# A change to a kernel

A Trainium2 kernel in raw Bass. Each change is traced through the code before it is run; then its result is given, and at the end why.

## The inputs

From the reference program:

~~~python
kernel_name = 'mk_cond_resid_d2_seqx_r2_7e80f1'
_drawn_inputs = setup_inputs
def setup_inputs(seed: int=0):
    np.random.seed(seed)
    _w = jnp.asarray
    def _rec_inputs():
        import jax
        import jax.numpy as jnp
        _rk = jax.random.key(seed)
        x = -7.109e-05 + 0.9999 * jax.random.normal(jax.random.fold_in(_rk, 1), (64, 128, 2048), jnp.float32)
        _lenS = 128 - jax.random.randint(jax.random.fold_in(_rk, 7), (64,), 0, max(1, 128 // 4) + 1, jnp.int32)
        _lenS2 = 128 - jax.random.randint(jax.random.fold_in(_rk, 8), (64,), 0, max(1, 128 // 4) + 1, jnp.int32)
        itok_B_0_15 = jax.random.randint(jax.random.fold_in(_rk, 11), (64,), 0, 16, jnp.int32)
        itok_B_4_50 = jax.random.randint(jax.random.fold_in(_rk, 12), (64,), 4, 51, jnp.int32)
        return (x, itok_B_0_15, itok_B_4_50)
    x, itok_B_0_15, itok_B_4_50 = _rec_inputs()
    def _L0_cond_setup():
        import jax, jax.numpy as jnp
        import numpy as np
        NUM_CONDITIONS = 16
        IN_CH = 128
        OUT_CH = 128
        B = 64
        T = 2048
        key = jax.random.key(seed)
        k_x, k_w, k_c = jax.random.split(key, 3)
        x = jax.random.normal(k_x, (B, IN_CH, T), dtype=jnp.float32)
        bound = float(np.sqrt(6.0 / IN_CH))
        weights = jax.random.uniform(k_w, (NUM_CONDITIONS, IN_CH, OUT_CH), dtype=jnp.float32, minval=-bound, maxval=bound)
        condition = jax.random.randint(k_c, (B,), 0, NUM_CONDITIONS, dtype=jnp.int64)
        return {'x': x, 'weights': weights, 'condition': condition}
    _L0_cond_all = _L0_cond_setup()
    _L0_cond_in = {k: v for k, v in _L0_cond_all.items() if k in ('weights',)}
    del _L0_cond_all
    def _L1_cond_setup():
        import jax, jax.numpy as jnp
        import numpy as np
        RANK = 16
        ALPHA = 16.0
        SCALING = ALPHA / RANK
        key = jax.random.key(seed)
        k1, k2, k3, k4 = jax.random.split(key, 4)
        batch, n_tok, d_in, d_out, n_adapters, rank = (8, 1024, 2048, 2048, 64, RANK)
        x = jax.random.normal(k1, (batch, n_tok, d_in), dtype=jnp.float32)
        A = jax.random.normal(k2, (n_adapters, d_out, rank), dtype=jnp.float32) * 0.02
        B = jax.random.normal(k3, (n_adapters, rank, d_in), dtype=jnp.float32)
        adapter_ids = jax.random.randint(k4, (batch,), 0, n_adapters, dtype=jnp.int32)
        return {'x': x, 'A': A, 'B': B, 'adapter_ids': adapter_ids}
    _L1_cond_all = _L1_cond_setup()
    _L1_cond_in = {k: v for k, v in _L1_cond_all.items() if k in ('A', 'B')}
    del _L1_cond_all
    return {'x': x, 'itok_B_0_15': itok_B_0_15, 'itok_B_4_50': itok_B_4_50, 'L0_cond_weights': _L0_cond_in['weights'], 'L1_cond_A': _L1_cond_in['A'], 'L1_cond_B': _L1_cond_in['B']}
def setup_inputs(seed=0):
    import zlib
    import numpy as np
    out = dict(_drawn_inputs(seed))
    spreads = {}
    factors = {}
    for name, (base, spread) in spreads.items():
        noise = np.random.default_rng([zlib.crc32(name.encode()), seed]).standard_normal(out[name].shape)
        drawn = base * np.exp(spread * noise) if base else spread * noise
        out[name] = jnp.asarray(drawn.astype(out[name].dtype))
    for name, factor in factors.items():
        out[name] = (out[name] * factor).astype(out[name].dtype)
    return out
~~~

## The kernel

This version passes the check below.

~~~python
from contextlib import ExitStack
import concourse.bass as bass
from concourse import mybir
F32 = mybir.dt.float32
F32R = mybir.dt.float32r
I32 = mybir.dt.int32
ALU = mybir.AluOpType
AX = mybir.AxisListType
P = 128
BATCHES, CHANNELS, TIME = 64, 128, 2048
CONDITIONS = 16
RANK = 16
HL = 2 * RANK
UNIT = 512
UNITS = TIME // UNIT
CHUNKS = UNIT // P
BLOCK = 32
STRIDE = TIME // BLOCK
BODY = 4
TURNS = BATCHES // BODY
SLOTS = BODY * UNITS
AHEAD = 2
BEHIND = UNITS
B_FOLD = TIME // 256
A_PARTS = 4
A_BLOCKS = STRIDE // A_PARTS
def live(count):
    return not (isinstance(count, int) and count <= 0)
def cond_lora_residual(nc, x, cond_ids, adapter_ids, weights, lora_a, lora_b, out):
    a_dram = lora_a.rearrange("n (p j) r -> n p (j r)", j=STRIDE)
    b_dram = lora_b.rearrange("n r (h f) -> n (r h) f", h=B_FOLD)
    with ExitStack() as ctx:
        def sbuf(name, shape, dtype=F32):
            return ctx.enter_context(nc.sbuf_tensor(name, shape, dtype))
        def psum(name):
            return ctx.enter_context(nc.psum_tensor(name, [P, UNIT], F32))
        def sem(name):
            return ctx.enter_context(nc.semaphore(name))
        ident = sbuf("ident", [P, P])
        m_all = sbuf("m_all", [P, CONDITIONS, P])
        ids = sbuf("ids", [1, 2, BATCHES], I32)
        x_in = [sbuf(f"x_in{k}", [P, TIME]) for k in range(BODY)]
        x_out = [sbuf(f"x_out{k}", [P, TIME]) for k in range(BODY)]
        a_raw = [sbuf(f"a_raw{i}", [P, STRIDE, RANK]) for i in range(2)]
        b_raw = [sbuf(f"b_raw{k}", [P, TIME // B_FOLD]) for k in range(BODY)]
        xt_hi = [sbuf(f"xt_hi{u}", [P, UNIT], F32R) for u in range(UNITS)]
        xt_lo = [sbuf(f"xt_lo{u}", [P, UNIT], F32R) for u in range(UNITS)]
        a_hl = [sbuf(f"a_hl{i}", [P, STRIDE, HL], F32R) for i in range(2)]
        at_part = [sbuf(f"at_part{i}", [P, A_BLOCKS, BLOCK]) for i in range(2)]
        at = [sbuf(f"at{i}", [P, TIME], F32R) for i in range(2)]
        bt = [sbuf(f"bt{i}", [P, UNITS * CHUNKS, HL], F32R) for i in range(2)]
        m_sel = [sbuf(f"m_sel{i}", [P, P]) for i in range(2)]
        y_t = sbuf("y_t", [P, P])
        y_rows = [sbuf(f"y_rows{i}", [P, P]) for i in range(2)]
        g = [sbuf(f"g{i}", [P, P], F32R) for i in range(2)]
        t_bank = [psum(f"t_bank{i}") for i in range(2)]
        f_bank = [psum(f"f_bank{i}") for i in range(2)]
        y_bank = [psum(f"y_bank{i}") for i in range(2)]
        small = psum("small")
        e_ps = small[:, 0:P]
        g_ps = small[:, P:2 * P]
        b_ps = psum("b_bank")[:, 0:2 * P]
        ids_in = sem("ids_in")
        w_in = sem("w_in")
        x0_loaded = [sem(f"x0_loaded{u}") for u in range(UNITS)]
        x_loaded = [sem(f"x_loaded{k}") for k in range(BODY)]
        a_loaded = [sem(f"a_loaded{i}") for i in range(2)]
        b_loaded = [sem(f"b_loaded{k}") for k in range(BODY)]
        stored = [sem(f"stored{k}") for k in range(BODY)]
        ident_zeroed = sem("ident_zeroed")
        zeroed = sem("zeroed")
        ident_made = sem("ident_made")
        consts_made = sem("consts_made")
        t_done = sem("t_done")
        hi_done = sem("hi_done")
        lo_done = sem("lo_done")
        y_done = sem("y_done")
        f_done = sem("f_done")
        evacuated = sem("evacuated")
        m_picked = sem("m_picked")
        y_copied = sem("y_copied")
        e_done = sem("e_done")
        rows_copied = sem("rows_copied")
        g_done = sem("g_done")
        g_rounded = sem("g_rounded")
        g_split = sem("g_split")
        a_rounded = sem("a_rounded")
        a_split = sem("a_split")
        b_turned = sem("b_turned")
        b_rounded = sem("b_rounded")
        b_split = sem("b_split")
        a_turned = sem("a_turned")
        at_made = sem("at_made")
        block = ctx.enter_context(nc.Block())
        @block.sync
        def _(sp):
            def load_x(q, k):
                sp.dma_start(x_in[k][:], x[BODY * q + k]).then_inc(x_loaded[k], 16)
            def load_a(k, adapter):
                for copy in range(2):
                    at_partition = 2 * BLOCK * (k % 2) + BLOCK * copy
                    sp.dma_start(a_raw[k // 2][at_partition:at_partition + BLOCK].rearrange("p j r -> p (j r)"),
                                 a_dram[adapter]).then_inc(a_loaded[k // 2], 16)
            def load_b(k, adapter):
                sp.dma_start(b_raw[k][:], b_dram[adapter]).then_inc(b_loaded[k], 16)
            def adapter_of(batch):
                return sp.value_load(ids[0:1, 1, bass.ds(batch, 1)], min_val=0,
                                     max_val=lora_a.shape[0] - 1)
            sp.dma_start(ids[0:1, 0, :], cond_ids).then_inc(ids_in, 16)
            sp.dma_start(ids[0:1, 1, :], adapter_ids).then_inc(ids_in, 16)
            for u in range(UNITS):
                sp.dma_start(x_in[0][:, UNIT * u:UNIT * (u + 1)],
                             x[0, :, UNIT * u:UNIT * (u + 1)]).then_inc(x0_loaded[u], 16)
                if u == 1:
                    sp.wait_ge(ids_in, 32)
                    adapter = adapter_of(0)
                    load_b(0, adapter)
            load_x(0, 1)
            load_a(0, adapter)
            adapter = adapter_of(1)
            load_b(1, adapter)
            load_a(1, adapter)
            sp.dma_start(m_all[:], weights.rearrange("m c d -> c m d")).then_inc(w_in, 16)
            load_x(0, 2)
            for k in (2, 3):
                adapter = adapter_of(k)
                load_b(k, adapter)
                load_a(k, adapter)
            def turn(q, last):
                for k in range(BODY):
                    b = BODY * q + k
                    if not last:
                        adapter = adapter_of(b + BODY)
                        sp.wait_ge(a_split, b + 1 if k % 2 else b + 2)
                        load_a(k, adapter)
                        sp.wait_ge(b_turned, b + 1)
                        load_b(k, adapter)
                    if not last or k == 0:
                        if live(UNITS * b):
                            sp.wait_ge(f_done, UNITS * b)
                        if k == 0:
                            load_x(q, BODY - 1)
                        else:
                            load_x(q + 1, k - 1)
                    if live(b):
                        sp.wait_ge(evacuated, UNITS * b)
                        sp.dma_start(out[b - 1], x_out[(k - 1) % BODY][:]).then_inc(stored[(k - 1) % BODY], 16)
            turn(0, False)
            with sp.Fori(1, TURNS - 1) as q:
                turn(q, False)
            turn(TURNS - 1, True)
            for u in range(UNITS):
                sp.wait_ge(evacuated, UNITS * (BATCHES - 1) + u + 1)
                sp.dma_start(out[BATCHES - 1, :, UNIT * u:UNIT * (u + 1)],
                             x_out[BODY - 1][:, UNIT * u:UNIT * (u + 1)]).then_inc(stored[BODY - 1], 16)
            for k in range(BODY):
                sp.wait_ge(stored[k], 16 * (TURNS if k < BODY - 1 else TURNS - 1 + UNITS))
        @block.gpsimd
        def _(pool):
            nc.gpsimd.memset(ident[:], 0.0).then_inc(ident_zeroed, 1)
            pool.wait_ge(ident_zeroed, 1)
            nc.gpsimd.affine_select(out=ident[:], in_=ident[:], compare_op=ALU.not_equal, fill=1.0, base=0,
                                    pattern=[[-1, P]], channel_multiplier=1).then_inc(ident_made, 1)
            def split_a(k, n):
                js = slice(STRIDE // 2 * (k % 2), STRIDE // 2 * (k % 2 + 1))
                raw, part = a_raw[k // 2][:, js, :], a_hl[k // 2][:, js, :]
                nc.gpsimd.tensor_copy(part[:, :, 0:RANK], raw).then_inc(a_rounded, 1)
                pool.wait_ge(a_rounded, n + 1)
                nc.gpsimd.tensor_tensor(part[:, :, RANK:HL], raw, part[:, :, 0:RANK], ALU.subtract).then_inc(a_split, 1)
            pool.wait_ge(a_loaded[0], 64)
            split_a(0, 0)
            split_a(1, 1)
            pool.wait_ge(ids_in, 32)
            pool.wait_ge(consts_made, 1)
            def turn(q, last):
                for k in range(BODY):
                    b = BODY * q + k
                    if live(UNITS * (b - 1)):
                        pool.wait_ge(f_done, UNITS * (b - 1))
                    ka, qa = (k + 2) % BODY, q + (k + 2) // BODY
                    more = not last or k < BODY - 2
                    if more and k % 2 == 0:
                        pool.wait_ge(a_loaded[ka // 2], 64 * (qa + 1))
                        if live(2 * b):
                            pool.wait_ge(a_turned, 2 * b)
                    cond = pool.value_load(ids[0:1, 0, bass.ds(b, 1)], min_val=0, max_val=CONDITIONS - 1)
                    nc.gpsimd.tensor_copy(m_sel[k % 2][:], m_all[:, cond, :]).then_inc(m_picked, 1)
                    if more:
                        split_a(ka, b + 2)
            turn(0, False)
            with pool.Fori(1, TURNS - 1) as q:
                turn(q, False)
            turn(TURNS - 1, True)
        @block.scalar
        def _(act):
            def round_unit(s, u):
                i = (u + AHEAD) % UNITS
                act.wait_ge(t_done, s + AHEAD + 1)
                if live(s + AHEAD + 1 - UNITS):
                    act.wait_ge(y_done, s + AHEAD + 1 - UNITS)
                nc.scalar.copy(xt_hi[i][:], t_bank[u % 2][:]).then_inc(hi_done, 1)
            def evacuate(k, u, count):
                act.wait_ge(f_done, count)
                nc.scalar.copy(x_out[k][:, UNIT * u:UNIT * (u + 1)], f_bank[u % 2][:]).then_inc(evacuated, 1)
            def place_at(k, part):
                first = A_BLOCKS * (2 * (k % 2) + part)
                to = at[k // 2][:].rearrange("m (p j) -> m j p", j=STRIDE)[:, first:first + A_BLOCKS, :]
                nc.scalar.copy(to, at_part[part][:]).then_inc(at_made, 1)
            round_unit(-2, UNITS - 2)
            round_unit(-1, UNITS - 1)
            for part in range(2):
                act.wait_ge(a_turned, part + 1)
                place_at(0, part)
            def turn(q, first, last):
                for k in range(BODY):
                    b = BODY * q + k
                    for u in range(UNITS):
                        s = SLOTS * q + UNITS * k + u
                        if not (last and UNITS * k + u + AHEAD >= SLOTS):
                            round_unit(s, u)
                        f = (UNITS * k + u - BEHIND - 1) % SLOTS
                        if not (first and UNITS * k + u < BEHIND + 1):
                            if f % UNITS == 0:
                                used = q if UNITS * k + u >= BEHIND + 1 else q - 1
                                if live(used):
                                    act.wait_ge(stored[f // UNITS], 16 * used)
                            evacuate(f // UNITS, f % UNITS, s - BEHIND)
                        if u in (2, 3) and not (last and k == BODY - 1):
                            act.wait_ge(a_turned, 2 * b + 1 + u)
                            if u == 2 and k % 2 and live(UNITS * (b - 1)):
                                act.wait_ge(f_done, UNITS * (b - 1))
                            place_at((k + 1) % BODY, u - 2)
            turn(0, True, False)
            with act.Fori(1, TURNS - 1) as q:
                turn(q, False, False)
            turn(TURNS - 1, False, True)
            for n in range(UNITS * BATCHES - BEHIND - 1, UNITS * BATCHES):
                if n % UNITS == 0:
                    act.wait_ge(stored[BODY - 1], 16 * (TURNS - 1))
                evacuate(n % SLOTS // UNITS, n % UNITS, n + 1)
        @block.vector
        def _(dve):
            def rest_of_unit(s, u):
                i = (u + AHEAD) % UNITS
                dve.wait_ge(hi_done, s + AHEAD + 1)
                nc.vector.tensor_tensor(xt_lo[i][:], t_bank[u % 2][:], xt_hi[i][:], ALU.subtract).then_inc(lo_done, 1)
            def split_b(k, b):
                part = bt[k % 2][:].rearrange("p (h f) c -> p h f c", h=B_FOLD)
                hi, lo = part[:, :, :, 0:RANK], part[:, :, :, RANK:HL]
                turned = b_ps.rearrange("p (f r h) -> p h f r", f=2, h=B_FOLD)
                dve.wait_ge(b_turned, b + 1)
                if live(UNITS * (b - 1)):
                    dve.wait_ge(y_done, UNITS * (b - 1))
                nc.vector.tensor_copy(hi, turned).then_inc(b_rounded, 1)
                dve.wait_ge(b_rounded, b + 1)
                nc.vector.tensor_tensor(lo, turned, hi, ALU.subtract).then_inc(b_split, 1)
            def turn_a(k, part):
                first = A_BLOCKS * (2 * (k % 2) + part)
                nc.vector.transpose(at_part[part][:], a_hl[k // 2][:, first:first + A_BLOCKS, :].bitcast(F32)).then_inc(a_turned, 1)
            def copy_y(k, b):
                dve.wait_ge(y_done, UNITS * b)
                nc.vector.tensor_copy(y_t[0:HL, :], y_bank[(k - 1) % 2][0:HL, 0:P]).then_inc(y_copied, 1)
            def make_rows(k, b):
                i = (k - 1) % 2
                dve.wait_ge(e_done, b)
                halves = e_ps[:, 0:HL].rearrange("c (n h r) -> c n r h", n=1, h=2).to_broadcast([P, 4, RANK, 2])
                rows = y_rows[i][:, 4 * RANK * i:4 * RANK * (i + 1)].rearrange("c (n r) -> c n r", r=RANK)
                nc.vector.tensor_reduce(rows, halves, AX.X, ALU.add).then_inc(rows_copied, 1)
            def make_g(k, b):
                i = (k - 1) % 2
                dve.wait_ge(g_done, b)
                if live(UNITS * (b - 2)):
                    dve.wait_ge(f_done, UNITS * (b - 2))
                nc.vector.tensor_copy(g[i][:], g_ps).then_inc(g_rounded, 1)
                dve.wait_ge(g_rounded, b)
                lo = slice(4 * RANK * i + HL, 4 * RANK * (i + 1))
                nc.vector.tensor_tensor(g[i][lo, :], g_ps[lo, :], g[i][lo, :], ALU.subtract).then_inc(g_split, 1)
            dve.wait_ge(ident_made, 1)
            nc.vector.memset(y_t[:], 0.0).then_inc(zeroed, 1)
            nc.vector.memset(y_rows[0][:], 0.0).then_inc(zeroed, 1)
            nc.vector.memset(y_rows[1][:], 0.0).then_inc(zeroed, 1)
            rest_of_unit(-2, UNITS - 2)
            split_b(0, 0)
            rest_of_unit(-1, UNITS - 1)
            dve.wait_ge(w_in, 16)
            nc.vector.tensor_tensor(m_all[:], m_all[:],
                                    ident[:].rearrange("p (m d) -> p m d", m=1).to_broadcast([P, CONDITIONS, P]),
                                    ALU.add).then_inc(consts_made, 1)
            dve.wait_ge(a_split, 1)
            turn_a(0, 0)
            turn_a(0, 1)
            dve.wait_ge(zeroed, 3)
            def turn(q, first, last):
                for k in range(BODY):
                    b = BODY * q + k
                    for u in range(UNITS):
                        s = SLOTS * q + UNITS * k + u
                        behind = not (first and k == 0)
                        if u == 0 and behind:
                            copy_y(k, b)
                        if not (last and UNITS * k + u + AHEAD >= SLOTS):
                            rest_of_unit(s, u)
                        if u == 0 and behind:
                            make_rows(k, b)
                            make_g(k, b)
                        if u == 0 and not (last and k == BODY - 1):
                            split_b((k + 1) % BODY, b + 1)
                        if u in (1, 2) and not (last and k == BODY - 1):
                            if u == 1:
                                dve.wait_ge(a_split, b + 2)
                            if live(2 * b + u):
                                dve.wait_ge(at_made, 2 * b + u)
                            turn_a((k + 1) % BODY, u - 1)
            turn(0, True, False)
            with dve.Fori(1, TURNS - 1) as q:
                turn(q, False, False)
            turn(TURNS - 1, False, True)
            copy_y(0, BATCHES)
            make_rows(0, BATCHES)
            make_g(0, BATCHES)
        @block.tensor
        def _(pe):
            def transpose_unit(s, position, turn_of_x):
                k, u = position // UNITS % BODY, position % UNITS
                loads = turn_of_x + 1 - (k == 0)
                if not live(loads):
                    pe.wait_ge(x0_loaded[u], 16)
                elif u == 0:
                    pe.wait_ge(x_loaded[k], 16 * loads)
                if live(s + AHEAD - 1):
                    pe.wait_ge(lo_done, s + AHEAD - 1)
                for c in range(CHUNKS):
                    col = UNIT * u + P * c
                    last = nc.tensor.transpose(t_bank[u % 2][:, P * c:P * (c + 1)], x_in[k][:, col:col + P], ident[:])
                last.then_inc(t_done, 1)
            def y_unit(k, u, s, b):
                pe.wait_ge(lo_done, s + 1)
                if u == 0:
                    pe.wait_ge(b_split, b + 1)
                for c in range(CHUNKS):
                    for half in (xt_hi, xt_lo):
                        last = nc.tensor.matmul(y_bank[k % 2][0:HL, 0:P], bt[k % 2][:, CHUNKS * u + c, :],
                                                half[u][:, P * c:P * (c + 1)],
                                                start=(u == 0 and c == 0 and half is xt_hi),
                                                stop=(u == UNITS - 1 and c == CHUNKS - 1 and half is xt_lo))
                last.then_inc(y_done, 1)
            def sum_halves(k, b):
                pe.wait_ge(y_copied, b)
                nc.tensor.transpose(e_ps, y_t[:], ident[:]).then_inc(e_done, 1)
            def mix_low_rank(k, b):
                pe.wait_ge(rows_copied, b)
                nc.tensor.matmul(g_ps, y_rows[(k - 1) % 2][:], m_sel[(k - 1) % 2][:],
                                 start=True, stop=True).then_inc(g_done, 1)
            def mix_unit(k, u, s, b):
                if live(s - BEHIND - 1):
                    pe.wait_ge(evacuated, s - BEHIND - 1)
                if u == 0:
                    pe.wait_ge(m_picked, b)
                nc.tensor.matmul(f_bank[u % 2][:], m_sel[(k - 1) % 2][:],
                                 x_in[(k - 1) % BODY][:, UNIT * u:UNIT * (u + 1)], start=True, stop=False)
            def add_low_rank(k, u, b):
                if u == 0:
                    pe.wait_ge(g_split, b)
                    if k % 2:
                        pe.wait_ge(at_made, 2 * b + 2)
                nc.tensor.matmul(f_bank[u % 2][:], g[(k - 1) % 2][:],
                                 at[(k - 1) % BODY // 2][:, UNIT * u:UNIT * (u + 1)],
                                 start=False, stop=True).then_inc(f_done, 1)
            def turn_b(k, b):
                for f in range(2):
                    last = nc.tensor.transpose(b_ps[:, P * f:P * (f + 1)], b_raw[k][:, P * f:P * (f + 1)], ident[:])
                last.then_inc(b_turned, 1)
            pe.wait_ge(ident_made, 1)
            transpose_unit(-2, 0, 0)
            transpose_unit(-1, 1, 0)
            pe.wait_ge(b_loaded[0], 16)
            turn_b(0, 0)
            pe.wait_ge(zeroed, 3)
            def turn(q, first, last):
                for k in range(BODY):
                    b = BODY * q + k
                    for u in range(UNITS):
                        s = SLOTS * q + UNITS * k + u
                        position = UNITS * k + u + AHEAD
                        behind = not (first and k == 0)
                        if not (last and position >= SLOTS):
                            transpose_unit(s, position, q + position // SLOTS)
                        if behind:
                            mix_unit(k, u, s, b)
                        if u == 1 and behind:
                            add_low_rank(k, 0, b)
                        if u == 0 and behind:
                            sum_halves(k, b)
                        if u > 0 and behind:
                            add_low_rank(k, u, b)
                        y_unit(k, u, s, b)
                        if u == 0 and not (last and k == BODY - 1):
                            kb, qb = (k + 1) % BODY, q + (k + 1) // BODY
                            pe.wait_ge(b_loaded[kb], 16 * (qb + 1))
                            turn_b(kb, b + 1)
                        if u == 0 and behind:
                            mix_low_rank(k, b)
            turn(0, True, False)
            with pe.Fori(1, TURNS - 1) as q:
                turn(q, False, False)
            turn(TURNS - 1, False, True)
            mix_unit(0, 0, UNITS * BATCHES, BATCHES)
            sum_halves(0, BATCHES)
            mix_unit(0, 1, UNITS * BATCHES + 1, BATCHES)
            mix_low_rank(0, BATCHES)
            add_low_rank(0, 0, BATCHES)
            add_low_rank(0, 1, BATCHES)
            for u in range(2, UNITS):
                mix_unit(0, u, UNITS * BATCHES + u, BATCHES)
                add_low_rank(0, u, BATCHES)
_INS = ['x', 'itok_B_0_15', 'itok_B_4_50', 'L0_cond_weights', 'L1_cond_A', 'L1_cond_B']
def kernel(**inputs):
    import numpy as np
    import concourse.bacc as bacc
    from concourse.bass_utils import run_bass_kernel_spmd
    nc = bacc.Bacc("TRN2", target_bir_lowering=False, num_devices=1)
    arrays, args = {}, []
    for name in _INS:
        a = np.ascontiguousarray(inputs[name])
        if name.startswith("itok"):
            a = a.reshape(1, -1)
        arrays[f"in_{name}"] = a
        args.append(nc.dram_tensor(f"in_{name}", a.shape, mybir.dt.from_np(a.dtype), kind="ExternalInput").ap())
    out = nc.dram_tensor("out", (BATCHES, CHANNELS, TIME), F32, kind="ExternalOutput").ap()
    cond_lora_residual(nc, *args, out)
    result = run_bass_kernel_spmd(nc, [arrays], core_ids=[0])
    return result.results[0]["out"]
~~~

## The check

Each version is built for the chip and then run in the instruction-level simulator with its race detector on. The run must end, and the outputs must be finite and agree with the reference within bounds. A version can fail by a data race, a semaphore race, a deadlock, NaN or inf, wrong values, a read of memory that it has not written, or a refusal by the build. The simulator fills memory that was never written with NaN and refuses most reads of bytes that still belong to an earlier tile. The race detector takes semaphore waits and drains, with what follows from them, as order. Queue order serves between TensorE's matmuls and transposes, except in the row-tile case below; on another engine it does not order a compute instruction's write after an earlier compute instruction's read, whatever the distance. It also counts as data races, when nothing orders them, two engines on one PSUM bank and 32-partition quadrant, reads included; two matmuls from different row tiles of one tiling mode into one bank and quadrant; and two Pool instructions in which different Q7 cores both read or both write the same 16 partitions, the cores being counted from each operand's start partition. A wait on an engine's compute instruction covers its earlier compute instructions. Most reads of SBUF or PSUM bytes last written under another tensor's name are refused, padding included.

## Change 1, to the kernel above

~~~diff
--- before.py
+++ after.py
@@ -37,7 +37,7 @@
         def sem(name):
             return ctx.enter_context(nc.semaphore(name))
         ident = sbuf("ident", [P, P])
-        m_all = sbuf("m_all", [P, CONDITIONS, P])
+        w_all = sbuf("w_all", [P, CONDITIONS, P])
         ids = sbuf("ids", [1, 2, BATCHES], I32)
         x_in = [sbuf(f"x_in{k}", [P, TIME]) for k in range(BODY)]
         x_out = [sbuf(f"x_out{k}", [P, TIME]) for k in range(BODY)]
@@ -62,7 +62,7 @@
         b_ps = psum("b_bank")[:, 0:2 * P]
         ids_in = sem("ids_in")
         w_in = sem("w_in")
-        x0_loaded = [sem(f"x0_loaded{u}") for u in range(UNITS)]
+        first_loaded = [sem(f"first_loaded{n}") for n in range(2 * UNITS)]
         x_loaded = [sem(f"x_loaded{k}") for k in range(BODY)]
         a_loaded = [sem(f"a_loaded{i}") for i in range(2)]
         b_loaded = [sem(f"b_loaded{k}") for k in range(BODY)]
@@ -70,13 +70,16 @@
         ident_zeroed = sem("ident_zeroed")
         zeroed = sem("zeroed")
         ident_made = sem("ident_made")
-        consts_made = sem("consts_made")
         t_done = sem("t_done")
         hi_done = sem("hi_done")
         lo_done = sem("lo_done")
         y_done = sem("y_done")
         f_done = sem("f_done")
         evacuated = sem("evacuated")
+        first_a_rounded = sem("first_a_rounded")
+        first_a_split = sem("first_a_split")
+        a_rounded = sem("a_rounded")
+        a_split = sem("a_split")
         m_picked = sem("m_picked")
         y_copied = sem("y_copied")
         e_done = sem("e_done")
@@ -84,13 +87,14 @@
         g_done = sem("g_done")
         g_rounded = sem("g_rounded")
         g_split = sem("g_split")
-        a_rounded = sem("a_rounded")
-        a_split = sem("a_split")
         b_turned = sem("b_turned")
         b_rounded = sem("b_rounded")
         b_split = sem("b_split")
         a_turned = sem("a_turned")
         at_made = sem("at_made")
+        def a_half(k):
+            js = slice(STRIDE // 2 * (k % 2), STRIDE // 2 * (k % 2 + 1))
+            return a_raw[k // 2][:, js, :], a_hl[k // 2][:, js, 0:RANK], a_hl[k // 2][:, js, RANK:HL]
         block = ctx.enter_context(nc.Block())
         @block.sync
         def _(sp):
@@ -106,21 +110,27 @@
             def adapter_of(batch):
                 return sp.value_load(ids[0:1, 1, bass.ds(batch, 1)], min_val=0,
                                      max_val=lora_a.shape[0] - 1)
+            def load_first(n):
+                b, cols = n // UNITS, slice(n % UNITS * UNIT, (n % UNITS + 1) * UNIT)
+                sp.dma_start(x_in[b][:, cols], x[b, :, cols]).then_inc(first_loaded[n], 16)
+            load_first(0)
             sp.dma_start(ids[0:1, 0, :], cond_ids).then_inc(ids_in, 16)
             sp.dma_start(ids[0:1, 1, :], adapter_ids).then_inc(ids_in, 16)
-            for u in range(UNITS):
-                sp.dma_start(x_in[0][:, UNIT * u:UNIT * (u + 1)],
-                             x[0, :, UNIT * u:UNIT * (u + 1)]).then_inc(x0_loaded[u], 16)
-                if u == 1:
-                    sp.wait_ge(ids_in, 32)
-                    adapter = adapter_of(0)
-                    load_b(0, adapter)
-            load_x(0, 1)
+            load_first(1)
+            sp.wait_ge(ids_in, 32)
+            adapter = adapter_of(0)
+            load_b(0, adapter)
+            load_first(2)
+            load_first(3)
+            load_first(4)
             load_a(0, adapter)
             adapter = adapter_of(1)
+            load_a(1, adapter)
             load_b(1, adapter)
-            load_a(1, adapter)
-            sp.dma_start(m_all[:], weights.rearrange("m c d -> c m d")).then_inc(w_in, 16)
+            load_first(5)
+            sp.dma_start(w_all[:], weights.rearrange("m c d -> c m d")).then_inc(w_in, 16)
+            load_first(6)
+            load_first(7)
             load_x(0, 2)
             for k in (2, 3):
                 adapter = adapter_of(k)
@@ -131,7 +141,10 @@
                     b = BODY * q + k
                     if not last:
                         adapter = adapter_of(b + BODY)
-                        sp.wait_ge(a_split, b + 1 if k % 2 else b + 2)
+                        if not live(b):
+                            sp.wait_ge(first_a_split, 2)
+                        elif k % 2 == 0:
+                            sp.wait_ge(a_split, b)
                         load_a(k, adapter)
                         sp.wait_ge(b_turned, b + 1)
                         load_b(k, adapter)
@@ -162,16 +175,13 @@
             nc.gpsimd.affine_select(out=ident[:], in_=ident[:], compare_op=ALU.not_equal, fill=1.0, base=0,
                                     pattern=[[-1, P]], channel_multiplier=1).then_inc(ident_made, 1)
             def split_a(k, n):
-                js = slice(STRIDE // 2 * (k % 2), STRIDE // 2 * (k % 2 + 1))
-                raw, part = a_raw[k // 2][:, js, :], a_hl[k // 2][:, js, :]
-                nc.gpsimd.tensor_copy(part[:, :, 0:RANK], raw).then_inc(a_rounded, 1)
-                pool.wait_ge(a_rounded, n + 1)
-                nc.gpsimd.tensor_tensor(part[:, :, RANK:HL], raw, part[:, :, 0:RANK], ALU.subtract).then_inc(a_split, 1)
-            pool.wait_ge(a_loaded[0], 64)
-            split_a(0, 0)
-            split_a(1, 1)
+                raw, hi, lo = a_half(k)
+                nc.gpsimd.tensor_copy(hi, raw).then_inc(a_rounded, 1)
+                pool.wait_ge(a_rounded, n - 1)
+                nc.gpsimd.tensor_tensor(lo, raw, hi, ALU.subtract).then_inc(a_split, 1)
             pool.wait_ge(ids_in, 32)
-            pool.wait_ge(consts_made, 1)
+            pool.wait_ge(w_in, 16)
+            pool.wait_ge(ident_made, 1)
             def turn(q, last):
                 for k in range(BODY):
                     b = BODY * q + k
@@ -184,7 +194,7 @@
                         if live(2 * b):
                             pool.wait_ge(a_turned, 2 * b)
                     cond = pool.value_load(ids[0:1, 0, bass.ds(b, 1)], min_val=0, max_val=CONDITIONS - 1)
-                    nc.gpsimd.tensor_copy(m_sel[k % 2][:], m_all[:, cond, :]).then_inc(m_picked, 1)
+                    nc.gpsimd.tensor_tensor(m_sel[k % 2][:], w_all[:, cond, :], ident[:], ALU.add).then_inc(m_picked, 1)
                     if more:
                         split_a(ka, b + 2)
             turn(0, False)
@@ -208,6 +218,10 @@
                 nc.scalar.copy(to, at_part[part][:]).then_inc(at_made, 1)
             round_unit(-2, UNITS - 2)
             round_unit(-1, UNITS - 1)
+            act.wait_ge(a_loaded[0], 64)
+            for h in range(2):
+                raw, hi, _ = a_half(h)
+                nc.scalar.copy(hi, raw).then_inc(first_a_rounded, 1)
             for part in range(2):
                 act.wait_ge(a_turned, part + 1)
                 place_at(0, part)
@@ -282,11 +296,11 @@
             rest_of_unit(-2, UNITS - 2)
             split_b(0, 0)
             rest_of_unit(-1, UNITS - 1)
-            dve.wait_ge(w_in, 16)
-            nc.vector.tensor_tensor(m_all[:], m_all[:],
-                                    ident[:].rearrange("p (m d) -> p m d", m=1).to_broadcast([P, CONDITIONS, P]),
-                                    ALU.add).then_inc(consts_made, 1)
-            dve.wait_ge(a_split, 1)
+            for h in range(2):
+                dve.wait_ge(first_a_rounded, h + 1)
+                raw, hi, lo = a_half(h)
+                nc.vector.tensor_tensor(lo, raw, hi, ALU.subtract).then_inc(first_a_split, 1)
+            dve.wait_ge(first_a_split, 2)
             turn_a(0, 0)
             turn_a(0, 1)
             dve.wait_ge(zeroed, 3)
@@ -298,16 +312,17 @@
                         behind = not (first and k == 0)
                         if u == 0 and behind:
                             copy_y(k, b)
+                        if u == 1 and behind:
+                            make_g(k, b)
                         if not (last and UNITS * k + u + AHEAD >= SLOTS):
                             rest_of_unit(s, u)
                         if u == 0 and behind:
                             make_rows(k, b)
-                            make_g(k, b)
                         if u == 0 and not (last and k == BODY - 1):
                             split_b((k + 1) % BODY, b + 1)
                         if u in (1, 2) and not (last and k == BODY - 1):
-                            if u == 1:
-                                dve.wait_ge(a_split, b + 2)
+                            if u == 1 and live(b):
+                                dve.wait_ge(a_split, b)
                             if live(2 * b + u):
                                 dve.wait_ge(at_made, 2 * b + u)
                             turn_a((k + 1) % BODY, u - 1)
@@ -322,9 +337,9 @@
         def _(pe):
             def transpose_unit(s, position, turn_of_x):
                 k, u = position // UNITS % BODY, position % UNITS
-                loads = turn_of_x + 1 - (k == 0)
+                loads = turn_of_x + 1 - (k < 2)
                 if not live(loads):
-                    pe.wait_ge(x0_loaded[u], 16)
+                    pe.wait_ge(first_loaded[UNITS * k + u], 16)
                 elif u == 0:
                     pe.wait_ge(x_loaded[k], 16 * loads)
                 if live(s + AHEAD - 1):
@@ -385,6 +400,8 @@
                         behind = not (first and k == 0)
                         if not (last and position >= SLOTS):
                             transpose_unit(s, position, q + position // SLOTS)
+                        if u == 1 and behind:
+                            mix_low_rank(k, b)
                         if behind:
                             mix_unit(k, u, s, b)
                         if u == 1 and behind:
@@ -398,8 +415,6 @@
                             kb, qb = (k + 1) % BODY, q + (k + 1) // BODY
                             pe.wait_ge(b_loaded[kb], 16 * (qb + 1))
                             turn_b(kb, b + 1)
-                        if u == 0 and behind:
-                            mix_low_rank(k, b)
             turn(0, True, False)
             with pe.Fori(1, TURNS - 1) as q:
                 turn(q, False, False)
~~~

### Trace

1. Hunks in order.
- `m_all` becomes `w_all`, same shape.
- `x0_loaded` (4) becomes `first_loaded` (8). `consts_made` is gone; `first_a_rounded` and `first_a_split` are new. `a_half` returns raw, hi and lo views.
- SP prologue: loads reordered, and batch 1's x arrives in four pieces instead of `load_x(0, 1)`.
- SP turn: the wait before `load_a` is rewritten.
- Pool: `split_a` counts shift by two, the first two splits leave Pool, the start waits are `w_in` and `ident_made`, and `m_sel` becomes an add of `ident`.
- ACT: two copies into `a_hl[0]` hi. DVE: two subtracts into `a_hl[0]` lo; the `m_all` add and the `w_in` wait are removed.
- DVE turn: `make_g` moves from u=0 to the start of u=1; the `a_split` wait is `b`.
- PE: `transpose_unit` uses `k < 2`; `mix_low_rank` moves from the end of u=0 to u=1 after the transposes.

2. Who writes `w_all`, and does every old user of `m_all` follow? The DMA writes it with `w_in`; the only reader is Pool's `tensor_tensor(m_sel..., w_all[:, cond, :], ident[:], ALU.add)`, behind `pool.wait_ge(w_in, 16)` and `pool.wait_ge(ident_made, 1)`. Nothing writes `w_all` afterwards. The identity for the residual is now added per selection, the same fp32 value. The operands are three fp32 [128,128] SBUF views with no PSUM, and all start at partition 0, so each Q7 core stays on its own partitions.

3. `m_sel` reuse: at b Pool writes `m_sel[b%2]` after `f_done` 4(b-1). The readers of the old contents are the mixes of batch b-2, run in PE turn b-1, the moved `mix_low_rank` included. That one precedes the `add_low_rank` calls of its turn, whose last brings `f_done` to 4(b-1). The write is ordered after it.

4. First x pieces: `first_loaded[n]` gets one DMA each. For k=1 in turn 0, `loads = 0+1-1 = 0`, so PE waits on `first_loaded[4+u]`, u=0..3, before each transpose. For k=1 in turn 1, loads is 1, and the first `x_loaded[1]` increment is `load_x(1, 1)` at SP k=2 of turn 0: 16. For k=0 reached from turn 0 (position 16), turn_of_x is 1 and loads is 1, as before. For k=2 in turn 0, loads is 1 and `load_x(0, 2)` supplies it. In the last turn (q=15), k=1 asks 16*15, and loads for turns 1..15 number 15. The counts agree. `mix_unit` of batch 1 runs at b=2, after all four transposes on the same queue had their waits.

5. SP prologue: `adapter_of(0)` follows `wait_ge(ids_in, 32)`, and the total of 32 comes from two DMAs. No other wait stands in it, so nothing can block it. `a_loaded[0]` reaches 64 from `load_a(0)` and `load_a(1)`, two DMAs each.

6. First A split: ACT waits `a_loaded[0]` 64, then copies hi halves h=0 and h=1; DVE waits `first_a_rounded` h+1 and subtracts. DVE reads `a_raw[0]` without its own DMA wait; is it ordered? The DMA reaches ACT by the full count of 64, ACT's copy increments `first_a_rounded`, and DVE waits on it. The two inputs of the subtract both start at partition 0, so the quadrant hang in the Trainium skill's VectorE page does not arise. `turn_a` reads the lo halves DVE itself wrote; `dve.wait_ge(first_a_split, 2)` is present, since, as that page says, the automatic DRAIN after each DVE op does not make a same-engine read-after-write safe. F32R outputs from ACT copy and DVE subtract are the forms already used for `xt_hi` and `xt_lo`, all in SBUF.

7. Prologue cycle? ACT runs units -2 and -1, then the copies, then waits `a_turned` 1. DVE's units -2 and -1 need `hi_done` 1 and 2, and `split_b(0,0)` needs PE's `turn_b(0,0)`, which needs only `ident_made`, `first_loaded[0]`, `first_loaded[1]` and `b_loaded[0]`. Then come the subtracts and `turn_a`. PE needs `zeroed` 3, issued early. No instruction waits on one behind it.

8. Refill of `a_raw[0]`: at b=0 SP waits `first_a_split` 2, which follows both ACT copies and both subtracts. k=1 needs no new wait, as SP has passed that one. At b=2, `a_split` 2: Pool splits one half of `a_raw[1]` in turn 0 (count 1) and the other half in turn 1 (count 2), so `a_raw[1]` is free. At b=4, `a_split` 4 covers batches 4 and 5. The old constant b+2 counted two extra splits, and the shift resolves it. The a_loaded increments past 64 come after ACT's wait on 64 through that chain, so they cannot race with it.

9. Pool counts: b=0 calls `split_a(2, 2)` and waits `a_rounded` 1; middle b=20: n=22, waits 21, the 21st copy; last is b=61: waits 62, and `a_split` ends at 62. DVE at turn b, u=1 starts turning one half of an `a_hl` buffer, split in Pool turn b-1, count b: b=0 has no wait, but its half, the second of `a_hl[0]`, is covered by `first_a_split` 2; b=62 waits 62. It is met.

10. Does Pool's first write of `a_hl[0]` (b=2, ka=0) pass ACT's or DVE's work? It waits `a_turned` 4: batches 0 and 1 turned, after the ACT writes and DVE subtracts. The raw data waits `a_loaded[0]` 128. Closed.

11. Bank `small` holds `e_ps` and `g_ps`. At turn b, PE writes `e_ps` at u=0 after `y_copied` b; the previous `g_ps` reads ended with `g_split` b-1, awaited by `add_low_rank(k,0,·)` in turn b-1. DVE reads `e_ps` in `make_rows` after `e_done` b. PE writes `g_ps` at u=1 after `rows_copied` b, so that read is over. DVE reads `g_ps` after `g_done` b; PE's next write to the bank is in turn b+1, behind the `g_split` b wait. No two engines meet there. `start=True` clears bits of the bank, but `e_ps` data is consumed and accumulates nothing.

12. Could the move deadlock PE and DVE? At turn b, PE u=0 needs `lo_done` 4b+1 and `b_split` b+1, both from earlier slots, and `y_copied` b, the first item of DVE's turn. DVE u=0: `rest_of_unit` needs `hi_done` 4b+3, from PE's transpose with `t_done` 4b+3; `make_rows` needs `e_done`; `split_b` needs `b_turned` b+2, issued by PE at u=0 with no need of `make_g`. At u=1 PE's transpose waits `lo_done` 4b+2, reached before. Then `mix_low_rank` waits `rows_copied` b, done. DVE's `make_g` waits `g_done` b, and PE's `add_low_rank` then gets `g_split` b. `mix_unit` u=1 sits between and needs `evacuated` 4b-4, which ACT produces at s=4b after `round_unit(4b)`, needing `f_done` 4b-4 from turn b-1. ACT's s=4b+1 does `round_unit` before waiting `f_done` 4b-3. No cycle at b=1, 30 or 63.

13. Reuse around `make_g`: `y_rows[i]` is rewritten two batches later, after DVE passed `g_done`; `g[i]` waits `f_done` 4(b-2); `y_t` is rewritten after `e_done`. The tail calls `make_rows(0, 64)` then `make_g(0, 64)`, while PE issues `mix_low_rank` before `add_low_rank`. The order matches.

14. Semaphores grow by five; SBUF and PSUM sizes are unchanged.

15. Weighing: no race, count error or cycle appears. The riskiest new access is Pool overwriting `a_hl[0]`, written first by ACT and DVE, closed by `pool.wait_ge(a_turned, 2 * b)`; next is the moved `g_ps` write, closed by `pe.wait_ge(rows_copied, b)`. The forecast is a pass.

Verdict before the run: it passes the check (chance of passing: 92 in 100).

### Result

The version passed the check.

## Why change 1 passed

A near version failed with a semaphore race:

~~~text
SemaphoreRace: Pool (I-442) increments semaphore 140:a_rounded from 2 to 3 and is not ordered after DVE (I-1129)'s wait for it >= 1, which can be met by Activation (I-726) (incremented it to 1) and also by this update: on hardware the wait may pass after either.
~~~

From that version to this one (the hunks that bear on the fault; 3 others are left out):

~~~diff
--- before.py
+++ after.py
@@ -77,4 +77,8 @@
         f_done = sem("f_done")
         evacuated = sem("evacuated")
+        first_a_rounded = sem("first_a_rounded")
+        first_a_split = sem("first_a_split")
+        a_rounded = sem("a_rounded")
+        a_split = sem("a_split")
         m_picked = sem("m_picked")
         y_copied = sem("y_copied")
@@ -173,5 +178,5 @@
                 raw, hi, lo = a_half(k)
                 nc.gpsimd.tensor_copy(hi, raw).then_inc(a_rounded, 1)
-                pool.wait_ge(a_rounded, n + 1)
+                pool.wait_ge(a_rounded, n - 1)
                 nc.gpsimd.tensor_tensor(lo, raw, hi, ALU.subtract).then_inc(a_split, 1)
             pool.wait_ge(ids_in, 32)
@@ -217,5 +222,5 @@
             for h in range(2):
                 raw, hi, _ = a_half(h)
-                nc.scalar.copy(hi, raw).then_inc(a_rounded, 1)
+                nc.scalar.copy(hi, raw).then_inc(first_a_rounded, 1)
             for part in range(2):
                 act.wait_ge(a_turned, part + 1)
@@ -293,8 +298,8 @@
             rest_of_unit(-1, UNITS - 1)
             for h in range(2):
-                dve.wait_ge(a_rounded, h + 1)
+                dve.wait_ge(first_a_rounded, h + 1)
                 raw, hi, lo = a_half(h)
-                nc.vector.tensor_tensor(lo, raw, hi, ALU.subtract).then_inc(a_split, 1)
-            dve.wait_ge(a_split, 1)
+                nc.vector.tensor_tensor(lo, raw, hi, ALU.subtract).then_inc(first_a_split, 1)
+            dve.wait_ge(first_a_split, 2)
             turn_a(0, 0)
             turn_a(0, 1)
~~~

The easiest place to break was the handover of the first A split from Pool to ACT and DVE, because the remaining splits stay on Pool. The near version let both groups increment one semaphore: ACT's `nc.scalar.copy(hi, raw).then_inc(a_rounded, 1)` and Pool's `tensor_copy(hi, raw).then_inc(a_rounded, 1)`. DVE waited `dve.wait_ge(a_rounded, h + 1)`.

Pool's first `split_a(2, 2)`, likely I-442, is gated by `ids_in`, `w_in`, `ident_made` and `a_loaded[1]`, none of which follows DVE's wait or ACT's increment. So DVE's wait for 1 (I-1129) could be met by ACT's I-726 or by Pool's update. The rule comes from the message: an increment that can also meet a wait must be ordered after that wait or after the increments that the wait counted.

The passing version gives the prologue `first_a_rounded` and `first_a_split`. Only ACT increments the first, and only DVE the second. `a_rounded` is incremented and awaited by Pool alone, so `pool.wait_ge(a_rounded, n - 1)` asks for 1 when n is 2 and 62 when n is 63.

Not run on a chip: with the shared semaphore an early Pool increment could let DVE subtract a hi half that ACT had not yet written.

The trace in hindsight. The forecast was right. Steps 6, 8 and 9 decided it: ACT feeds `first_a_rounded`, DVE feeds `first_a_split`, and Pool's counts run from 1 to 62. Recounted: five more semaphores (four pieces, two first-split names, less `consts_made`).

One gap: no step says that `first_a_rounded` and `a_rounded` must be separate because Pool's first two splits are ordered neither after DVE's prologue waits nor after the ACT increments that those waits count. Step 8 argues a semaphore race only for `a_loaded`, and step 15 ranks the `a_hl[0]` overwrite highest, while the near version failed on the semaphore. The pass settles, for the simulator, the doubts on the moved `mix_low_rank` and `make_g`.

To carry over. When the first trips of a pipelined step move to other engines while the rest stay, list every engine that increments each semaphore involved, and check that each increment able to meet a wait is ordered after it or after the increments that it counted, or sits on a semaphore of its own.
